# A change to a kernel

A Trainium2 kernel in raw Bass. Each change is traced through the code before it is run; then its result is given, and at the end why.

## The inputs

From the reference program:

~~~python
kernel_name = 'mk_conv_attn_hybrid_d4_conv_nchw512_r4_a5e32b'
~~~

The reference program's inputs, by name, type and shape:

~~~text
x: float32 [4, 128, 16, 16]
L0_conv_norm_gamma: float32 [128]
L0_conv_norm_beta: float32 [128]
L0_conv_wq: float32 [128, 128]
L0_conv_bq: float32 [128]
L0_conv_wk: float32 [128, 128]
L0_conv_bk: float32 [128]
L0_conv_wv: float32 [128, 128]
L0_conv_bv: float32 [128]
L0_conv_wp: float32 [128, 128]
L0_conv_bp: float32 [128]
L1_conv_squeeze_w: float32 [16, 128]
L1_conv_squeeze_b: float32 [16]
L1_conv_expand1x1_w: float32 [64, 16]
L1_conv_expand1x1_b: float32 [64]
L1_conv_expand3x3_w: float32 [64, 16, 3, 3]
L1_conv_expand3x3_b: float32 [64]
L2_attn_Wq: float32 [128, 128]
L2_attn_Wk: float32 [128, 128]
L2_attn_Wv: float32 [128, 128]
L2_attn_Wo: float32 [128, 128]
L2_ffn_weight: float32 [128, 128]
L2_ffn_bias: float32 [128]
L3_attn_W_K: float32 [8, 16, 128]
L3_attn_W_Q: float32 [8, 16, 128]
L3_attn_W_V: float32 [8, 16, 128]
L3_attn_W_O: float32 [128, 128]
L3_ffn_W_router: float32 [128, 8]
L3_ffn_W1: float32 [8, 128, 512]
L3_ffn_b1: float32 [8, 512]
L3_ffn_W2: float32 [8, 512, 128]
L3_ffn_b2: float32 [8, 128]
~~~

## The kernel

This version passes the check below. Parts that the changes do not touch are left out, as marked.

~~~python
from contextlib import ExitStack
import concourse.bass as bass
from concourse import mybir
ALU = mybir.AluOpType
ACT = mybir.ActivationFunctionType
AX = mybir.AxisListType
F32 = mybir.dt.float32
BF16 = mybir.dt.bfloat16
F32R = mybir.dt.float32r
U32 = mybir.dt.uint32
C = 128
B, HH, WW = 4, 16, 16
LANES = 2
T = HH * WW
TT = T // 128
NT = B * TT
HEADS, HD = 8, 16
HP = 32
HG = 4
SQ = 16
BAND_FROM = 64
PW = WW + 2
E, HID = 8, 512
HC = HID // 128
UNITS = 6
TOK = B * T
BLOCKS = 2 * E
RING = 4
PIECES = 4
NEG = -1e30
LARGEST = 3e38
ROUND = 1.5 * 2.0 ** 23
WIDTHS = dict(
# ... lines 34 to 38 left out
AT = {}
# ... lines 40 to 43 left out
PACKED = _at
FIRST = AT["wq"]
EARLY = AT["aq"]
GAMMA, BETA, BQ, BK, BV, BP, BSQ, BCONV = range(8)
def build(nc, x, packed, w1, w2, routes, out):
    with ExitStack() as ctx:
        attention_memory = ExitStack()
        def sb(name, shape, dt=F32, scope=ctx):
            return scope.enter_context(nc.sbuf_tensor(name, shape, dt))
        def each(name, shape, dt=F32, n=B, scope=ctx):
            return [sb(f"{name}{i}", shape, dt, scope) for i in range(n)]
        def sem(name):
            return ctx.enter_context(nc.semaphore(name))
        def sems(name, n=B):
            return [sem(f"{name}{i}") for i in range(n)]
        bank = [ctx.enter_context(nc.psum_tensor(f"bank{i}", [128, 512], F32)) for i in range(8)]
        two = [bank[4 * (n % 2) + 2 * (n // 2):][:2] for n in range(B)]
        lane = [bank[4 * (n % 2):][:4] for n in range(B)]
        h_bank = [lane[0][0], lane[0][1], lane[1][0], lane[1][1]]
        y_bank = [lane[0][3], lane[1][3]]
        r_bank = [h_bank[HC - 1], lane[0][2]]
        pk = sb("pk", [128, PACKED])
        def const(name, lo=0, hi=None):
            return pk[:, AT[name] + lo:AT[name] + (WIDTHS[name] if hi is None else hi)]
        def vec(i):
            return pk[:, AT["vecs"] + i:AT["vecs"] + i + 1]
        ident = const("ident")
        neghalf = sb("neghalf", [128, B])
        idle_work = sb("idle_work", [128, 512], BF16)
        bq_scaled = sb("bq_scaled", [128, 1])
        w_fold = sb("w_fold", [128, 128])
        b_fold = sb("b_fold", [128, 1])
        w_sum = sb("w_sum", [128, 2])
        w_mean = sb("w_mean", [128, 2])
        w_less = sb("w_less", [128, 128])
        w_eff = sb("w_eff", [128, 128])
        cmv = sb("cmv", [128, B, 2])
        csq = sb("csq", [128, B])
# ... lines 82 to 114 left out
        conv_memory = ExitStack()
        xs = each("xs", [128, T], scope=conv_memory)
        hn = each("hn", [128, T], scope=conv_memory)
        v0 = each("v0", [128, T], scope=conv_memory)
        x1 = each("x1", [128, T], scope=conv_memory)
        spad = each("spad", [96, HH + 2, PW], scope=conv_memory)
        conv_out = each("conv_out", [128, T], scope=conv_memory)
        conv_memory.close()
        w_hi += [sb(f"w_hi{e}", [128, 2, HID], F32R) for e in range(E // 2, E)]
        w_lo += [sb(f"w_lo{e}", [128, 2, HID], F32R) for e in range(E // 2, E)]
        prob = each("prob", [128, 2, 512], scope=attention_memory)
        probT = each("probT", [128, 2, 512], scope=attention_memory)
        early_prob = each("early_prob", [128, 512], n=2, scope=attention_memory)
        first_memory = ExitStack()
        q = each("q", [128, T], scope=first_memory)
        k = each("k", [128, T], scope=first_memory)
        first_memory.close()
        kM = each("kM", [128, HEADS, T], F32R, n=2, scope=attention_memory)
        rb = each("rb", [128, TT, HEADS, HD], n=2, scope=attention_memory)
        rT = each("rT", [128, T], n=2, scope=attention_memory)
        attnT = each("attnT", [128, TT, 128], n=2, scope=attention_memory)
        q_hi = each("q_hi", [128, 2, T], F32R, n=2, scope=attention_memory)
        q_lo = each("q_lo", [128, 2, T], F32R, n=2, scope=attention_memory)
        k_parts = each("k_parts", [128, 2, T], F32R, n=2, scope=attention_memory)
        attention_memory.close()
        hb = each("hb", [128, HC, 512], n=2)
        hhi = each("hhi", [128, HC, 512], F32R, n=2)
        hlo = each("hlo", [128, HC, 512], F32R, n=2)
        sb("outputs_of_attention", [128, 3 * 1024])
        yc = each("yc", [128, 512], n=2)
        comb_b = each("comb_b", [128, 512], n=RING)
        combT = sb("combT", [E, TOK])
        group_in = sem("group_in")
        consts_in, consts2_in, out_stored = (sem(n) for n in ("consts_in", "consts2_in", "out_stored"))
        x_in = sems("x_in")
        idle_work_ready = sem("idle_work_ready")
        w_in = sems("w_in", 2)
        dve_step, pool_pre, act_pre = sem("dve_step"), sem("pool_pre"), sem("act_pre")
# ... lines 153 to 173 left out
        s_full, max_ready, exp_done, pT_full, pT_ready = (
            sems(n) for n in ("s_full", "max_ready", "exp_done", "pT_full", "pT_ready"))
# ... lines 176 to 179 left out
        gap_ready, exp_gap, comb_ready, combT_full, combT_ready, routes_stored = (
            sem(n) for n in ("gap_ready", "exp_gap", "comb_ready", "combT_full", "combT_ready", "routes_stored"))
# ... lines 182 to 186 left out
        A_WQ, A_WK, A_WV, A_WO = ([const(f"{layer}{n}") for layer in "ac"] for n in "qkvo")
        A_MASK = [[const("band0"), const("band1")], [const("causal1", 128, 256), const("causal1")]]
        IS_LOW, SIGNED_SCALE = const("halves", 0, 1), const("halves", 1, 2)
        PAIRS = ((0, 1), (2, 3))
        LANE_NORMS = ((0, 0), (0, 1), (1, 0), (2, 0), (1, 1), (2, 1), (3, 0), (3, 1))
        LAST_NORM, LAST_ROUTES = 2, 6
        LAST_PARTS = (slice(0, 384), slice(384, 512))
        def normed(j, n):
            return LANE_NORMS.index((j, n // LANES)) + 1
        def passed(a, n):
            return a * (B // LANES) + n // LANES
        def earlier(a, n):
            return (a, n - LANES) if n >= LANES else (a - 1, n + LANES)
        def later(a, n):
            return (a, n + LANES) if n < LANES else (a + 1, n - LANES)
        def norm_bank(j, n):
            return (two[n][0], lane[n][2], lane[n][0], lane[n][2])[j]
        def logits_at(n):
            return lane[n][2][:, 0:TT * E]
        def other(n):
            return (n + 2) % B
        SCORE_BANKS = ((1, range(0, 2)), (0, range(0, 4)), (1, range(2, 4)),
                       (0, range(4, 8)), (1, range(4, 6)), (1, range(6, 8)))
        SECOND_HALF = next(u for u, (_, heads) in enumerate(SCORE_BANKS) if heads[0] >= HG)
        def unit_query(u):
            return SCORE_BANKS[u][0]
        def unit_heads(n, u):
            query, heads = SCORE_BANKS[u]
            return [h ^ (2 * (n % 2)) for h in heads] if query == 1 else list(heads)
        def prob_of(n, u):
            if unit_query(u) == 0:
                return early_prob[n % 2]
            return prob[n][:, sum(unit_query(v) for v in range(u)) % 2, :]
        def unit_keys(a, u):
            return slice(BAND_FROM if (a, unit_query(u)) == (0, 1) else 0, unit_width(u))
        def unit_width(u):
            return (unit_query(u) + 1) * 128
        def row(h):
            return HP * (h % HG) + HD * (h // HG)
        def opening_unit(n, r):
            return next(u for u in range(UNITS) if r in [h % HG for h in unit_heads(n, u)])
        def value_rows(n, kt, h):
            g, r = divmod(h, HG)
            return vh[n][:, kt, g * HG * HP + r * HP:g * HG * HP + (r + 1) * HP]
        def tiles(ap):
            return ap.rearrange("q (i c) -> q i c", i=TT)
        block = ctx.enter_context(nc.Block())
        @block.sync
        def _(sp):
# ... lines 236 to 239 left out
            def load_weights(e):
                raw = w_raw[e % 2]
                sp.dma_start(raw[:, 0, :], w1[e]).then_inc(w_in[e % 2], 16)
                sp.dma_start(raw[:, 1, :].rearrange("p (j c) -> p j c", j=HC),
                             w2[e].rearrange("(j p) c -> p j c", p=128)).then_inc(w_in[e % 2], 16)
            def load_gates(blk):
                h, e = divmod(blk, E)
                sp.dma_start(comb_b[blk % RING][:, :],
                             routes[e:e + 1, h * 512:(h + 1) * 512].to_broadcast([128, 512])
                             ).then_inc(comb_in[blk % RING], 16)
            def load_next_weights(e):
                sp.wait_ge(w_ready, PIECES * (e - 1))
                load_weights(e)
            def place_keys(a, n):
                l = n % 2
                sp.wait_ge(kM_zeroed[l], 1)
                sp.wait_ge(k_parts_ready[l], passed(a, n) + 1)
                for h in range(HG, HEADS):
                    rows = slice(HP * (h % HG), HP * (h % HG) + HP)
                    sp.dma_start(kM[l][rows, h, :].bitcast(F32), k_parts[l][rows, h // HG, :].bitcast(F32)
                                 ).then_inc(kM2_ready[l], 16)
# ... lines 261 to 292 left out
        def _(pool):
            G = nc.gpsimd
# ... lines 295 to 301 left out
            def zero_keys(l):
                if l == 0:
                    pool.wait_ge(s0_full, B)
                G.memset(kM[l][:, HG:HEADS, :].bitcast(F32), 0.0).then_inc(kM_zeroed[l], 1)
            zero_keys(1)
            def power(j, n):
                pool.wait_ge(ln_ve[n % 2], normed(j, n))
                G.tensor_tensor(rstd[n][:, :], mv[n][:, :, 1], neghalf[:, 0:TT], ALU.pow).then_inc(ln_rstd[n % 2], 1)
            def after_norm(j, n):
                pool.wait_ge(ln_h[n % 2], normed(j, n))
            def add_quantized(n):
                l, done = n % 2, n // 2
                pool.wait_ge(quantized[l], done + 1)
                y, z = fy[l], fz[l]
                G.tensor_tensor(z[:, :, :], z[:, :, :], y[:, :, :], ALU.subtract).then_inc(ffn_step[l], 1)
                pool.wait_ge(ffn_step[l], 2 * done + 1)
                G.tensor_tensor(z[:, :, :], z[:, :, :], y[:, :, :], ALU.add).then_inc(ffn_step[l], 1)
                pool.wait_ge(ffn_step[l], 2 * done + 2)
                G.tensor_tensor(t[n][:, :, :], t[n][:, :, :], z[:, :, :], ALU.add).then_inc(x3_ready[l], 1)
            def lower_tokens(n):
                cols = slice(n * T, (n + 1) * T)
                pool.wait_ge(lnT_ready[n % 2], normed(3, n))
                G.tensor_tensor(xlo[:, cols], hT[n][:, :], xhi[:, cols].bitcast(F32), ALU.subtract
                                ).then_inc(xlo_ready, 1)
            def masked_keys(a, n):
                pool.wait_ge(k_parts_ready[n % 2], passed(a, n) + 1)
                for h in unit_heads(n, 2):
                    last = G.tensor_scalar(kM[n % 2][:, h, :], k_parts[n % 2][:, 0, :].bitcast(F32),
                                           const("headmask", h, h + 1), 1.0, ALU.mult, ALU.mult)
                last.then_inc(kM_more_ready[n % 2], 1)
            for j in range(2):
                if j == 1:
                    zero_keys(0)
                for p, ns in enumerate(PAIRS):
                    pool.wait_ge(ve_ready, 2 * j + p + 1)
                    of = slice(ns[0], ns[-1] + 1)
                    G.tensor_tensor(grstd[:, of], gve[:, of], neghalf[:, of], ALU.pow).then_inc(rstd_ready, 1)
            def zero_unseen(n):
                pool.wait_ge(pT0_full, n + 1)
                G.memset(prob[n][:, 0:2, :].rearrange("q b (h k) -> q (b h) k", k=T)[:, :, 0:BAND_FROM], 0.0
                         ).then_inc(unseen_zeroed[n], 1)
            def split_weights(e, i):
                if i == 0:
                    pool.wait_ge(w_in[e % 2], 32 * (e // 2 + 1))
                if i == 0 and e >= E // 2:
                    pool.wait_ge(tok_full, B)
                layer, cols = i // 2, slice(i % 2 * 256, i % 2 * 256 + 256)
                G.tensor_copy(w_hi[e][:, layer, cols], w_raw[e % 2][:, layer, cols]).then_inc(w_upper, 1)
                pool.wait_ge(w_upper, e * PIECES + i + 1)
                G.tensor_tensor(w_lo[e][:, layer, cols], w_raw[e % 2][:, layer, cols],
                                w_hi[e][:, layer, cols].bitcast(F32), ALU.subtract).then_inc(w_ready, 1)
                pool.wait_ge(w_ready, e * PIECES + i + 1)
# ... lines 354 to 447 left out
        def _(act):
            act.dma_start(pk[:, 0:FIRST], packed[:, 0:FIRST]).then_inc(group_in, 16)
            act.dma_start(xs[B - 1][:, :], x[B - 1]).then_inc(x_in[B - 1], 16)
            act.wait_ge(group_in, 16)
            nc.scalar.activation(bq_scaled[:, :], vec(BQ), ACT.Copy, scale=float(C) ** -0.5).then_inc(act_pre, 1)
            act.wait_ge(act_pre, 1)
            act.wait_ge(pool_pre, 1 + 2 * B)
            def copy(dst, src, scale=1.0):
                return nc.scalar.activation(dst, src, ACT.Copy, scale=scale)
            def turned(j, n):
                act.wait_ge(lnT_full[n % 2], normed(j, n))
                if j == 3:
                    copy(xhi[:, n * T:(n + 1) * T], norm_bank(j, n)[:, 0:T])
                if j == 3:
                    copy(acc[:, n * T:(n + 1) * T], norm_bank(j, n)[:, T:2 * T])
                copy(hT[n][:, :], norm_bank(j, n)[:, 0:T]).then_inc(lnT_ready[n % 2], 1)
            def upper_keys(a, n):
                act.wait_ge(ak_full[n % 2], passed(a, n) + 1)
                copy(k_parts[n % 2][:, :, :], lane[n][1][:, :].rearrange("r (g t) -> r g t", g=2)
                     ).then_inc(k_hi_ready[n % 2], 1)
            def upper_queries(a, n):
                act.wait_ge(aq_full[n % 2], passed(a, n) + 1)
                if passed(a, n):
                    b, m = earlier(a, n)
                    act.wait_ge(s_full[m], (b + 1) * UNITS)
                copy(q_hi[n % 2][:, :, :], lane[n][0][:, :].rearrange("r (g t) -> r g t", g=2), SIGNED_SCALE
                     ).then_inc(q_hi_ready[n % 2], 1)
            def masked_keys(a, n):
                act.wait_ge(k_parts_ready[n % 2], passed(a, n) + 1)
                for h in unit_heads(n, 0):
                    last = copy(kM[n % 2][:, h, :], k_parts[n % 2][:, 0, :].bitcast(F32),
                                const("headmask", h, h + 1))
                last.then_inc(kM_ready[n % 2], 1)
            def exps(a, n, u):
                act.wait_ge(max_ready[n], a * UNITS + u + 1)
                if u >= 2:
                    act.wait_ge(pT_full[n], a * UNITS + u - 1)
                if a == 0 and u < 3 and unit_query(u) == 1:
                    act.wait_ge(unseen_zeroed[n], 1)
                width, keys = unit_width(u), unit_keys(a, u)
                for i, h in enumerate(unit_heads(n, u)):
                    of = slice(i * width + keys.start, i * width + keys.stop)
                    last = nc.scalar.activation(
                        prob_of(n, u)[:, of], lane[n][u % 2][:, of], ACT.Exp,
                        bias=negmax[n][:, unit_query(u), h:h + 1], scale=-1.0, accum_out=sums[n][:, unit_query(u), row(h) // HD:row(h) // HD + 1])
                last.then_inc(exp_done[n], 1)
            def probs_turned(a, n, u):
                act.wait_ge(pT_full[n], a * UNITS + u + 1)
                if u >= 2:
                    act.wait_ge(mixed[n % 2], passed(a, n) * UNITS + u - 1)
                copy(probT[n][:, u % 2, :], lane[n][2][:, :]).then_inc(pT_ready[n], 1)
            def exp_of_gap(h):
                act.wait_ge(gap_ready, h + 1)
                of = slice(h * NT // 2, (h + 1) * NT // 2)
                nc.scalar.activation(gap[:, of], gap[:, of], ACT.Exp).then_inc(exp_gap, 1)
            def turn_routes(h):
                act.wait_ge(combT_full, h + 1)
                copy(combT[:, h * 512:(h + 1) * 512], r_bank[h][0:E, :]).then_inc(combT_ready, 1)
# ... lines 506 to 517 left out
            def inverse_sums_turned(a, n):
                act.wait_ge(rT_full[n % 2], passed(a, n) + 1)
                copy(rT[n % 2][:, :], lane[n][2][:, 0:T]).then_inc(rT_ready[n % 2], 1)
            def first_queries(n):
                act.wait_ge(qk_full, n + 1)
                nc.scalar.activation(q[n][:, :], two[n][0][:, 0:T], ACT.Identity, bias=bq_scaled[:, :],
                                     scale=float(C) ** -0.5).then_inc(qk_ready, 1)
            def first_keys(n):
                act.wait_ge(qk_full, n + 1)
                nc.scalar.activation(k[n][:, :], two[n][0][:, T:2 * T], ACT.Identity, bias=vec(BK)
                                     ).then_inc(qk_ready, 1)
            def first_exps(n):
                act.wait_ge(max0_ready, n + 1)
                for i in range(TT):
                    last = nc.scalar.activation(
                        prob[n][:, 0, i * T:(i + 1) * T], two[n][0][:, i * T:(i + 1) * T], ACT.Exp,
                        bias=negmax[n][:, 0, i:i + 1], accum_out=sums[n][:, 0, i:i + 1])
                last.then_inc(exp0_done, 1)
            def first_probs_turned(n):
                act.wait_ge(pT0_full, n + 1)
                copy(probT[n][:, 0, :], two[n][1][:, :]).then_inc(pT0_ready, 1)
            def folded():
                act.wait_ge(fold_full, 1)
                copy(w_fold[:, :], two[1][1][:, 0:128])
                nc.scalar.activation(b_fold[:, :], two[1][1][:, 128:129], ACT.Identity, bias=vec(BP)
                                     ).then_inc(fold_ready, 1)
            def squeezed(n):
                act.wait_ge(sq_full, n + 1)
                for g in range(2):
                    last = nc.scalar.activation(
                        spad[n][32 * g:32 * g + 32, 1:HH + 1, 2 - g:2 - g + WW],
                        two[n][1][32 * g:32 * g + 32, 0:T].rearrange("c (y x) -> c y x", y=HH), ACT.Relu,
                        bias=vec(BSQ)[32 * g:32 * g + 32, :])
                last.then_inc(spad_ready, 1)
            def convolved(n):
                act.wait_ge(conv_full, n + 1)
                nc.scalar.activation(conv_out[n][:, :], two[n][0][:, 0:T], ACT.Relu, bias=vec(BCONV)
                                     ).then_inc(conv_ready, 1)
# ... lines 556 to 722 left out
        def _(pe):
            mm = nc.tensor.matmul
            def group_stats(j, p):
                pe.wait_ge(cs_ready, 2 * j + p + 1)
                ns = PAIRS[p]
                mm(two[ns[0]][1][:, 0:4], const("group"), cmv[:, ns[0]:ns[-1] + 1, :],
                   start=True, stop=True).then_inc(gs_ready, 1)
            def turn(j, n):
                pe.wait_ge(ln_h[n % 2], normed(j, n))
                if (j, n // 2) in ((0, 1), (1, 0), (1, 1), (3, 0)):
                    b, m = {0: (0, n - 2), 1: later(0, n), 3: (1, n + 2)}[j]
                    pe.wait_ge(pT_ready[m], b * UNITS + 1)
                if j == 2:
                    b, m = earlier(1, n)
                    pe.wait_ge(exp_done[m], b * UNITS + UNITS - 1)
                for i in range(TT):
                    last = nc.tensor.transpose(norm_bank(j, n)[:, i * 128:(i + 1) * 128], ht[n][:, i, :], ident)
                    if j == 3:
                        last = nc.tensor.transpose(norm_bank(j, n)[:, T + i * 128:T + (i + 1) * 128], t[n][:, i, :],
                                                   ident)
                last.then_inc(lnT_full[n % 2], 1)
            def product(j, n):
                pe.wait_ge(lnT_ready[n % 2], normed(j, n))
                if j == 1:
                    pe.wait_ge(w_eff_ready, 1)
                for i in range(TT):
                    if j == 1:
                        last = mm(lane[n][2][:, T + i * 128:T + (i + 1) * 128], hT[n][:, i * 128:(i + 1) * 128],
                                  w_eff[:, :], start=True, stop=True)
                    else:
                        last = mm(logits_at(n)[:, i * E:(i + 1) * E], hT[n][:, i * 128:(i + 1) * 128],
                                  const("router"), start=True, stop=True)
                last.then_inc((ffn_full if j == 1 else lg_full)[n % 2], 1)
            def project_keys(a, n):
                pe.wait_ge(lnT_ready[n % 2], normed(2 * a, n))
                if passed(a, n):
                    b, m = earlier(a, n)
                    pe.wait_ge(exp_done[m], (b + 1) * UNITS)
                for g in range(2):
                    last = mm(lane[n][1][:, g * T:(g + 1) * T], A_WK[a][:, g * 128:(g + 1) * 128], hT[n][:, :],
                              start=True, stop=True)
                last.then_inc(ak_full[n % 2], 1)
            def project_queries(a, n):
                pe.wait_ge(lnT_ready[n % 2], normed(2 * a, n))
                if passed(a, n):
                    b, m = earlier(a, n)
                    pe.wait_ge(exp_done[m], b * UNITS + UNITS - 1)
                for g in range(2):
                    last = mm(lane[n][0][:, g * T:(g + 1) * T], A_WQ[a][:, g * 128:(g + 1) * 128], hT[n][:, :],
                              start=True, stop=True)
                last.then_inc(aq_full[n % 2], 1)
            def values(a, n):
                pe.wait_ge(k_parts_ready[n % 2], passed(a, n) + 1)
                for i in range(TT):
                    last = mm(lane[n][1][:, i * 128:(i + 1) * 128], hT[n][:, i * 128:(i + 1) * 128], A_WV[a],
                              start=True, stop=True)
                last.then_inc(atv_full[n % 2], 1)
            def scores(a, n, u):
                if u == 0:
                    pe.wait_ge(q_lo_ready[n % 2], passed(a, n) + 1)
                if u == 0:
                    pe.wait_ge(kM_ready[n % 2], passed(a, n) + 1)
                if u == 1:
                    pe.wait_ge(kM_more_ready[n % 2], passed(a, n) + 1)
                if u == SECOND_HALF:
                    pe.wait_ge(kM2_ready[n % 2], HG * 16 * (passed(a, n) + 1))
                if u == 1:
                    pe.wait_ge(av_ready[n % 2], passed(a, n) + 1)
                if u >= 2:
                    pe.wait_ge(exp_done[n], a * UNITS + u - 1)
                width = unit_width(u)
                i, heads = unit_query(u), unit_heads(n, u)
                keys = unit_keys(a, u)
                dst = lane[n][u % 2][:, :].rearrange("q (h k) -> q h k", k=width)
                g = heads[0] // HG
                for part in (q_hi, q_lo):
                    last = mm(dst[:, :, keys], part[n % 2][:, g, i * 128:(i + 1) * 128],
                              kM[n % 2][:, heads[0]:heads[-1] + 1, keys],
                              start=(part is q_hi), stop=(part is q_lo), skip_group_check=True)
                last.then_inc(s_full[n], 1)
            def turn_probs(a, n, u):
                p = passed(a, n)
                pe.wait_ge(exp_done[n], a * UNITS + u + 1)
                if u > 0:
                    pe.wait_ge(pT_ready[n], a * UNITS + u)
                elif p:
                    pe.wait_ge(t_ready[n % 2], p)
                if u == 1:
# ... lines 811 to 814 left out
                for i in range(4):
                    last = nc.tensor.transpose(lane[n][2][:, i * 128:(i + 1) * 128],
                                               prob_of(n, u)[:, i * 128:(i + 1) * 128], ident)
                last.then_inc(pT_full[n], 1)
            def mix(a, ns, u):
                for n in ns:
                    p = passed(a, n)
                    pe.wait_ge(pT_ready[n], a * UNITS + u + 1)
                    if u == 0:
                        pe.wait_ge(av_ready[n % 2], p + 1)
# ... lines 825 to 832 left out
                for kt, i, n in products:
# ... lines 834 to 836 left out
                    at = (i * key_tiles + kt) * 128
                    last = mm(lane[n][3][HP * r:HP * r + HP, col:col + 128], value_rows(n, kt, h),
                              probT[n][:, u % 2, at:at + 128], start=(u == opening_unit(n, r) and kt == 0),
                              stop=(u, kt) == (UNITS - 1, key_tiles - 1), tile_position=(0, HP * r), skip_group_check=True)
                    if (kt, i) == (key_tiles - 1, 4 // key_tiles - 1):
                        last.then_inc(mixed[n % 2], 1)
            def turn_inverse_sums(a, n):
                pe.wait_ge(rb_ready[n % 2], passed(a, n) + 1)
                pe.wait_ge(pT_ready[n], (a + 1) * UNITS)
                for i in range(TT):
                    last = nc.tensor.transpose(lane[n][2][:, i * 128:(i + 1) * 128],
                                               rb[n % 2][:, i, :, :].rearrange("q h d -> q (h d)"), ident)
                last.then_inc(rT_full[n % 2], 1)
            def project_out(a, n):
                pe.wait_ge(attn_ready[n % 2], passed(a, n) + 1)
                for i in range(TT):
                    last = mm(lane[n][2][:, i * 128:(i + 1) * 128], attnT[n % 2][:, i, :], A_WO[a],
                              start=True, stop=True)
                last.then_inc(wo_full[n % 2], 1)
            def turn_routes(h):
                pe.wait_ge(comb_ready, h + 1)
                if h == 0:
                    pe.wait_ge(exp_done[3], 2 * UNITS)
                for i in range(NT // 2):
                    last = nc.tensor.transpose(r_bank[h][0:E, i * 128:(i + 1) * 128], comb[:, h * NT // 2 + i, :],
                                               ident)
                last.then_inc(combT_full, 1)
            def hidden(blk, chunks=range(HC)):
                h, e = divmod(blk, E)
                cols = slice(h * 512, (h + 1) * 512)
                if h == 0:
                    pe.wait_ge(w_ready, PIECES * (e + 1))
                if e == 0:
                    pe.wait_ge(xlo_ready, 2 * h + 2)
                for j in chunks:
                    if blk >= 1:
                        pe.wait_ge(h_ready, (blk - 1) * HC + j + 1)
                        if j % 2 == 0:
                            pe.wait_ge(hhi_ready[0], (blk - 1) * HC // 2 + j // 2 + 1)
                    elif j == HC - 1:
                        pe.wait_ge(combT_ready, 1)
                    else:
                        pe.wait_ge(exp_done[2 + j // 2], 2 * UNITS - 1 + j % 2)
                    chunk = slice(j * 128, (j + 1) * 128)
                    mm(h_bank[j][:, :], w_hi[e][:, 0, chunk], xhi[:, cols], start=True, stop=False)
                    mm(h_bank[j][:, :], w_hi[e][:, 0, chunk], xlo[:, cols], start=False, stop=False)
                    mm(h_bank[j][:, :], w_lo[e][:, 0, chunk], xhi[:, cols], start=False, stop=True).then_inc(h_full, 1)
            def down(blk, part=0, cols=slice(0, 512)):
                e, sums = blk % E, y_bank[(blk + part) % 2][:, cols]
                if blk >= 2:
                    pe.wait_ge(yc_ready, blk - 1 + part)
                for j in range(HC):
# ... lines 889 to 896 left out
            def keep_clock(free, times):
                for _ in range(times):
                    mm(free, idle_work[:, 0:128], idle_work[:, 0:free.shape[1]], start=True, stop=True)
            def first_project(n):
                pe.wait_ge(hn_ready, n + 1)
                mm(two[n][0][:, 0:T], const("wq"), hn[n][:, :], start=True, stop=True)
                mm(two[n][0][:, T:2 * T], const("wk"), hn[n][:, :], start=True, stop=True).then_inc(qk_full, 1)
            def first_values(n):
                pe.wait_ge(fold_ready, 1)
                for i in range(TT):
                    last = mm(two[n][1][:, i * 128:(i + 1) * 128], hn[n][:, i * 128:(i + 1) * 128], w_fold[:, :],
                              start=True, stop=True)
                last.then_inc(v_full, 1)
            def first_scores(n):
                pe.wait_ge(qk_ready, 2 * (n + 1))
                for i in range(TT):
                    last = mm(two[n][0][:, i * T:(i + 1) * T], q[n][:, i * 128:(i + 1) * 128], k[n][:, :],
                              start=True, stop=True)
                last.then_inc(s0_full, 1)
            def first_turn(n):
                pe.wait_ge(p0_ready, n + 1)
                pe.wait_ge(v_ready, n + 1)
                for kt in range(TT):
                    for i in range(TT):
                        last = nc.tensor.transpose(
                            two[n][1][:, kt * T + i * 128:kt * T + (i + 1) * 128],
                            prob[n][:, 0, i * T + kt * 128:i * T + (kt + 1) * 128], ident)
                last.then_inc(pT0_full, 1)
            def first_mix(n):
                pe.wait_ge(pT0_ready, n + 1)
                for kt in range(TT):
                    last = mm(two[n][0][:, 0:T], v0[n][:, kt * 128:(kt + 1) * 128],
                              probT[n][:, 0, kt * T:(kt + 1) * T], start=(kt == 0), stop=(kt == TT - 1))
                last.then_inc(av0_full, 1)
            def fold():
                mm(two[1][1][:, 0:128], const("wv"), const("wp"), start=True, stop=True)
                mm(two[1][1][:, 128:129], const("wp"), vec(BV), start=True, stop=True).then_inc(fold_full, 1)
            def turn_tokens(n):
                pe.wait_ge(x2_ready, n + 1)
                for i in range(TT):
                    last = nc.tensor.transpose(two[n][1][:, i * 128:(i + 1) * 128],
                                               x1[n][:, i * 128:(i + 1) * 128], ident)
                last.then_inc(tok_full, 1)
            def squeeze(n):
                pe.wait_ge(hn_ready, B + n + 1)
                mm(two[n][1][0:96, 0:T], const("squeeze"), hn[n][:, :], start=True, stop=True).then_inc(sq_full, 1)
            def convolve(n):
                pe.wait_ge(spad_ready, n + 1)
                pe.wait_ge(spad2_ready, n + 1)
                for dy in range(3):
                    last = mm(two[n][0][:, 0:T], const("conv")[0:96, dy * 128:(dy + 1) * 128],
                              spad[n][:, dy:dy + HH, 1:1 + WW], start=(dy == 0), stop=(dy == 2))
                last.then_inc(conv_full, 1)
            def weight_means():
                pe.wait_ge(w_sums_ready, 1)
                mm(two[0][1][:, 8:10], const("mean"), w_sum[:, :], start=True, stop=True).then_inc(w_means_ready, 1)
            rest_a = two[3][1][:, :]
            rest_b = two[0][0][:, :]
            pe.wait_ge(idle_work_ready, 1)
            keep_clock(rest_a, 8)
            pe.wait_ge(group_in, 16)
# ... lines 958 to 1202 left out
        def _(dve):
            V = nc.vector
            count = [0]
            done = {}
            def step(ins):
                count[0] += 1
                ins.then_inc(dve_step, 1)
                dve.wait_ge(dve_step, count[0])
            def mark(ins):
                count[0] += 1
                ins.then_inc(dve_step, 1)
                return count[0]
            def first_stats(j, n, src):
                if j == 0:
                    dve.wait_ge(x_in[n], 16)
                else:
                    dve.wait_ge(x1_ready, n + 1)
                done[n] = mark(V.bn_stats(stats[n][:, 0, 0:6], src[n][:, :]))
            def group_moments(j, p):
                ns = PAIRS[p]
                of = slice(ns[0], ns[-1] + 1)
                for n in ns:
                    dve.wait_ge(dve_step, done[n])
                    done[n] = mark(V.bn_aggr(cmv[:, n, :], stats[n][:, 0, 0:6]))
                dve.wait_ge(dve_step, done[ns[-1]])
                step(V.tensor_tensor(csq[:, of], cmv[:, of, 0], cmv[:, of, 0], ALU.mult))
                V.tensor_tensor(cmv[:, of, 1], cmv[:, of, 1], csq[:, of], ALU.add).then_inc(cs_ready, 1)
            def group_variance(j, p, eps):
                ns = PAIRS[p]
                of = slice(ns[0], ns[-1] + 1)
                dve.wait_ge(gs_ready, 2 * j + p + 1)
                step(V.tensor_copy(gmv[:, of, :], two[ns[0]][1][:, 0:4].rearrange("c (n s) -> c n s", n=2)))
                step(V.tensor_tensor(gsq[:, of], gmv[:, of, 0], gmv[:, of, 0], ALU.mult))
                V.scalar_tensor_tensor(gve[:, of], gmv[:, of, 1], eps, gsq[:, of], ALU.add, ALU.subtract
                                       ).then_inc(ve_ready, 1)
            def norm_variance(ns):
                done = {}
                for n in ns:
                    for i in range(TT):
                        last = V.bn_stats(stats[n][:, i, 0:6], t[n][:, i, :])
                    done[n] = mark(last)
                for n in ns:
                    dve.wait_ge(dve_step, done[n])
                    for i in range(TT):
                        last = V.bn_aggr(mv[n][:, i, :], stats[n][:, i, :])
                    last.then_inc(ln_ve[n % 2], 1)
            def norm(j, n):
                dve.wait_ge(ln_rstd[n % 2], normed(j, n))
                for i in range(TT):
                    last = V.tensor_scalar(ht[n][:, i, :], t[n][:, i, :], mv[n][:, i, 0:1], rstd[n][:, i:i + 1],
                                           ALU.subtract, ALU.mult)
                last.then_inc(ln_h[n % 2], 1)
            def lower_keys(a, n):
                dve.wait_ge(k_hi_ready[n % 2], passed(a, n) + 1)
                parts = k_parts[n % 2][:, :, :]
                V.scalar_tensor_tensor(parts, lane[n][1][:, :].rearrange("r (g t) -> r g t", g=2), IS_LOW,
                                       parts.bitcast(F32), ALU.mult, ALU.subtract).then_inc(k_parts_ready[n % 2], 1)
            def lower_queries(a, n):
                dve.wait_ge(q_hi_ready[n % 2], passed(a, n) + 1)
                V.scalar_tensor_tensor(q_lo[n % 2][:, :, :], lane[n][0][:, :].rearrange("r (g t) -> r g t", g=2),
                                       SIGNED_SCALE, q_hi[n % 2][:, :, :].bitcast(F32), ALU.mult, ALU.subtract
                                       ).then_inc(q_lo_ready[n % 2], 1)
            def masked_keys(a, n):
                dve.wait_ge(k_parts_ready[n % 2], passed(a, n) + 1)
                first = unit_heads(n, 0)[0]
                heads = slice(first, first + 2)
                shape = [128, 2, T]
                V.tensor_tensor(kM[n % 2][:, heads, :],
                                k_parts[n % 2][:, 0:1, :].bitcast(F32).to_broadcast(shape),
                                const("headmask")[:, heads].unsqueeze(2).to_broadcast(shape), ALU.mult
                                ).then_inc(kM_ready[n % 2], 1)
            def copy_values(a, n):
                dve.wait_ge(atv_full[n % 2], passed(a, n) + 1)
                halves = vh[n][:, :, :].rearrange("k t (g x) -> k (t g) x", g=2)[:, :, 0:HG * HP]
                V.tensor_copy(halves.rearrange("k s (r p) -> k s r p", p=HP)[:, :, :, 0:HD],
                              lane[n][1][:, 0:T].rearrange("k (s r d) -> k s r d", r=HG, d=HD)).then_inc(av_ready[n % 2], 1)
            def largest(a, n, u):
                dve.wait_ge(s_full[n], a * UNITS + u + 1)
                i, width, keys = unit_query(u), unit_width(u), unit_keys(a, u)
                for at, h in enumerate(unit_heads(n, u)):
                    of = slice(at * width + keys.start, at * width + keys.stop)
                    scored = lane[n][u % 2][:, of]
                    last = V.tensor_tensor_reduce(
                        out=scored, in0=scored, in1=A_MASK[a][i][:, keys], scale=-1.0, scalar=LARGEST,
                        op0=ALU.add, op1=ALU.min, accum_out=negmax[n][:, i, h:h + 1])
                last.then_inc(max_ready[n], 1)
            def best_experts(h):
                for ready in lg_ready:
                    dve.wait_ge(ready, h + 1)
                of = slice(h * NT // 2, (h + 1) * NT // 2)
                for i in range(h * NT // 2, (h + 1) * NT // 2):
                    last = V.max(top[:, i, :], lg[:, i, :])
                step(last)
                V.tensor_tensor(gap[:, of], top[:, of, 1], top[:, of, 0], ALU.subtract).then_inc(gap_ready, 1)
                for i in range(h * NT // 2, (h + 1) * NT // 2):
                    last = V.max_index(topi[:, i, :], top[:, i, :], lg[:, i, :])
                step(last)
                step(V.tensor_copy(topf[:, of, :], topi[:, of, 0:2]))
            def gates(h):
                of = slice(h * NT // 2, (h + 1) * NT // 2)
                shape = [128, NT // 2, E]
                def wide(ap):
                    return ap.unsqueeze(2).to_broadcast(shape)
                iota = const("iota").unsqueeze(1).to_broadcast(shape)
                dve.wait_ge(exp_gap, h + 1)
                step(V.tensor_scalar(den[:, of], gap[:, of], 1.0, None, ALU.add))
                step(V.reciprocal(gate[:, of, 0], den[:, of]))
                step(V.tensor_tensor(gate[:, of, 1], gap[:, of], gate[:, of, 0], ALU.mult))
                V.tensor_tensor(comb[:, of, :], iota, wide(topf[:, of, 0]), ALU.is_equal)
                step(V.tensor_tensor(oneh[:, of, :], iota, wide(topf[:, of, 1]), ALU.is_equal))
                V.tensor_tensor(comb[:, of, :], comb[:, of, :], wide(gate[:, of, 0]), ALU.mult)
                step(V.tensor_tensor(oneh[:, of, :], oneh[:, of, :], wide(gate[:, of, 1]), ALU.mult))
                V.tensor_tensor(comb[:, of, :], comb[:, of, :], oneh[:, of, :], ALU.add).then_inc(comb_ready, 1)
            def split_hidden(blk, chunks=range(HC)):
                if blk >= 2 and chunks[0] == 0:
                    dve.wait_ge(y_full, blk - 1)
                if blk == 0 and chunks[0] == 0:
                    for n in PAIRS[1]:
                        dve.wait_ge(pT_full[n], 2 * UNITS)
                for j in chunks:
                    dve.wait_ge(h_ready, blk * HC + j + 1)
# ... lines 1324 to 1328 left out
            def copy_probs(a, n, u):
                dve.wait_ge(pT_full[n], a * UNITS + u + 1)
                if u >= 2:
                    dve.wait_ge(mixed[n % 2], passed(a, n) * UNITS + u - 1)
                V.tensor_copy(probT[n][:, u % 2, :], lane[n][2][:, :]).then_inc(pT_ready[n], 1)
            def add_bias(n):
                dve.wait_ge(ffn_full[n % 2], n // 2 + 1)
                V.tensor_tensor(fy[n % 2][:, :, :], tiles(lane[n][2][:, T:2 * T]), tiles(const("fb")),
                                ALU.add).then_inc(ffn_copied[n % 2], 1)
            def quantized_variance(n):
                dve.wait_ge(x3_ready[n % 2], n // 2 + 1)
                norm_variance([n])
            def inverse_sums(a, n):
                dve.wait_ge(exp_done[n], (a + 1) * UNITS)
                step(V.reciprocal(rinv[n][:, :, :], sums[n][:, :, :]))
                V.tensor_copy(rb[n % 2][:, :, :, :], rinv[n][:, :, :].unsqueeze(3).to_broadcast([128, TT, HEADS, HD])
                              ).then_inc(rb_ready[n % 2], 1)
            def normalize(a, n):
                dve.wait_ge(rT_ready[n % 2], passed(a, n) + 1)
                dve.wait_ge(mixed[n % 2], (passed(a, n) + 1) * UNITS)
                V.tensor_tensor(attnT[n % 2][:, :, :], lane[n][3][:, 0:T].rearrange("d (n q) -> d n q", n=TT),
                                rT[n % 2][:, :].rearrange("d (n q) -> d n q", n=TT), ALU.mult).then_inc(attn_ready[n % 2], 1)
            def add_attention(a, n):
                l, p = n % 2, passed(a, n)
                dve.wait_ge(wo_full[l], p + 1)
                V.tensor_tensor(t[n][:, :, :], tiles(lane[n][2][:, 0:T]), t[n][:, :, :], ALU.add
                                ).then_inc(t_ready[l], 1)
                dve.wait_ge(t_ready[l], p + 1)
            def quantize(n):
                dve.wait_ge(ffn_copied[n % 2], n // 2 + 1)
                y, z = fy[n % 2], fz[n % 2]
                step(V.tensor_scalar(z[:, :, :], y[:, :, :], -1.0, 1.0, ALU.max, ALU.min))
                step(V.tensor_scalar(z[:, :, :], z[:, :, :], 7.0, ROUND, ALU.mult, ALU.add))
                V.tensor_scalar(z[:, :, :], z[:, :, :], ROUND, 1.0 / 7.0,
                                ALU.subtract, ALU.mult).then_inc(quantized[n % 2], 1)
            def logits(n):
                dve.wait_ge(lg_full[n % 2], n // 2 + 1)
                V.tensor_copy(lg[:, n * TT:(n + 1) * TT, :],
                              logits_at(n).rearrange("q (i e) -> q i e", i=TT)).then_inc(lg_ready[n % 2], 1)
            def affine(p):
                dve.wait_ge(rstd_ready, p + 1)
                for n in PAIRS[p]:
                    done[n] = mark(V.tensor_tensor(ga[:, n:n + 1], grstd[:, n:n + 1], vec(GAMMA), ALU.mult))
                for n in PAIRS[p]:
                    dve.wait_ge(dve_step, done[n])
                    done[n] = mark(V.scalar_tensor_tensor(gb[:, n:n + 1], gmv[:, n, 0:1], ga[:, n:n + 1], vec(BETA),
                                                          ALU.mult, ALU.subtract))
            def normed_input(n):
                dve.wait_ge(dve_step, done[n])
                V.tensor_scalar(hn[n][:, :], xs[n][:, :], ga[:, n:n + 1], gb[:, n:n + 1],
                                ALU.mult, ALU.subtract).then_inc(hn_ready, 1)
            def first_values(n):
                dve.wait_ge(v_full, n + 1)
                V.tensor_copy(v0[n][:, :], two[n][1][:, 0:T]).then_inc(v_ready, 1)
            def first_largest(n):
                dve.wait_ge(s0_full, n + 1)
                V.tensor_reduce(negmax[n][:, 0, 0:TT], two[n][0][:, :].rearrange("q (i k) -> q i k", i=TT),
                                AX.X, ALU.max, negate=True).then_inc(max0_ready, 1)
            def first_probs(n):
                dve.wait_ge(exp0_done, n + 1)
                step(V.reciprocal(rinv[n][:, 0, 0:TT], sums[n][:, 0, 0:TT]))
                for i in range(TT):
                    last = V.tensor_scalar(prob[n][:, 0, i * T:(i + 1) * T], prob[n][:, 0, i * T:(i + 1) * T],
                                           rinv[n][:, 0, i:i + 1], None, ALU.mult)
                last.then_inc(p0_ready, 1)
            def first_residual(n):
                dve.wait_ge(av0_full, n + 1)
                V.scalar_tensor_tensor(x1[n][:, :], two[n][0][:, 0:T], b_fold[:, :], xs[n][:, :], ALU.add, ALU.add
                                       ).then_inc(x1_ready, 1)
            def normed_residual(n):
                dve.wait_ge(rstd_ready, 2 + n // 2 + 1)
                V.tensor_scalar(hn[n][:, :], x1[n][:, :], gmv[:, n, 0:1], grstd[:, n:n + 1],
                                ALU.subtract, ALU.mult).then_inc(hn_ready, 1)
            def weight_sums():
                dve.wait_ge(consts2_in, 16)
                V.tensor_reduce(w_sum[:, 0:1], const("fw"), AX.X, ALU.add)
                V.tensor_reduce(w_sum[:, 1:2], const("fw"), AX.X, ALU.add, apply_absolute_value=True
                                ).then_inc(w_sums_ready, 1)
            def weight_means():
                dve.wait_ge(w_means_ready, 1)
                V.tensor_copy(w_mean[:, :], two[0][1][:, 8:10]).then_inc(w_mean_read, 1)
            def squeezed(n):
                if n == 0:
                    dve.wait_ge(pool_pre, 1 + 2 * B)
                dve.wait_ge(sq_full, n + 1)
                V.tensor_scalar(spad[n][64:96, 1:HH + 1, 0:WW],
                                two[n][1][64:96, 0:T].rearrange("c (y x) -> c y x", y=HH), vec(BSQ)[64:96, :], 0.0,
                                ALU.add, ALU.max).then_inc(spad2_ready, 1)
            def second_residual(n):
                dve.wait_ge(conv_ready, n + 1)
                V.tensor_tensor(x1[n][:, :], x1[n][:, :], conv_out[n][:, :], ALU.add).then_inc(x2_ready, 1)
            def tokens(ns):
                for n in ns:
                    dve.wait_ge(tok_full, n + 1)
                    done[n] = mark(V.tensor_copy(t[n][:, :, :], tiles(two[n][1][:, 0:T])))
                for n in ns:
                    dve.wait_ge(dve_step, done[n])
            V.memset(idle_work[:, :], 0.0).then_inc(idle_work_ready, 1)
            first_stats(0, 0, xs)
            first_stats(0, 1, xs)
            group_moments(0, 0)
            first_stats(0, 2, xs)
            first_stats(0, 3, xs)
            dve.wait_ge(group_in, 16)
            group_variance(0, 0, 1e-6)
            group_moments(0, 1)
            affine(0)
# ... lines 1436 to 1636 left out
            def weigh(blk, cols=slice(0, 512), part=0):
                dve.wait_ge(y_full, blk + 1 + part)
                dve.wait_ge(comb_in[blk % RING], 16 * (blk // RING + 1))
                V.scalar_tensor_tensor(yc[blk % 2][:, cols], y_bank[(blk + part) % 2][:, cols],
                                       const("b2", blk % E, blk % E + 1), comb_b[blk % RING][:, cols],
                                       ALU.add, ALU.mult).then_inc(yc_ready, 1)
            def add_up(blk, cols=slice(0, 512), weighed=0):
                dve.wait_ge(yc_ready, weighed or blk + 1)
                h = blk // E
                if blk % E == 0:
                    for l in range(LANES):
                        dve.wait_ge(lnT_ready[l], normed(3, 2 * h + l))
                sums_at = acc[:, h * 512 + cols.start:h * 512 + cols.stop]
                V.tensor_tensor(sums_at, sums_at, yc[blk % 2][:, cols], ALU.add).then_inc(acc_ready, 1)
# ... lines 1651 to 1673 left out
def kernel(**inputs):
# ... lines 1675 to 1679 left out
    def paired_rows(w):
        return w.reshape(2, HG, HD, 128).transpose(1, 0, 2, 3).reshape(128, 128)
    def twice(w):
        return np.repeat(w.reshape(128, HEADS, 1, HD), 2, axis=2).reshape(128, 256)
# ... lines 1684 to 1698 left out
    def mask(valid):
        return np.where(valid, 0.0, NEG).astype(f32)
# ... lines 1701 to 1704 left out
    parts = dict(
# ... lines 1706 to 1712 left out
        fw=a["L2_ffn_weight"], fb=np.tile(a["L2_ffn_bias"][None, :], (128, 2)),
# ... lines 1714 to 1719 left out
        iota=np.tile(np.arange(8, dtype=f32)[None, :], (128, 1)),
# ... lines 1721 to 1729 left out
    ins = [nc.dram_tensor(n, v.shape, F32, kind="ExternalInput").ap() for n, v in arrays.items()]
    out = nc.dram_tensor("out", (B, C, T), F32, kind="ExternalOutput").ap()
    routes = nc.dram_tensor("routes", (E, TOK), F32, kind="Internal").ap()
# ... lines 1733 to 1736 left out
~~~

## The check

Each version is built for the chip and then run in the instruction-level simulator with its race detector on. The run must end, and the outputs must be finite and agree with the reference within bounds. A version can fail by a data race, a semaphore race, a deadlock, NaN or inf, wrong values, a read of memory that it has not written, or a refusal by the build. The simulator fills memory that was never written with NaN and refuses most reads of bytes that still belong to an earlier tile.

## Change 1, to the kernel above

~~~diff
--- before.py
+++ after.py
@@ -69,7 +69,6 @@
             return pk[:, AT["vecs"] + i:AT["vecs"] + i + 1]
         ident = const("ident")
         neghalf = sb("neghalf", [128, B])
-        idle_work = sb("idle_work", [128, 512], BF16)
         bq_scaled = sb("bq_scaled", [128, 1])
         w_fold = sb("w_fold", [128, 128])
         b_fold = sb("b_fold", [128, 1])
@@ -136,6 +135,8 @@
         q_hi = each("q_hi", [128, 2, T], F32R, n=2, scope=attention_memory)
         q_lo = each("q_lo", [128, 2, T], F32R, n=2, scope=attention_memory)
         k_parts = each("k_parts", [128, 2, T], F32R, n=2, scope=attention_memory)
+        masked = each("masked", [128, 2, 512], n=2, scope=attention_memory)
+        idle_work = masked[0][:, 0, 0:256].bitcast(BF16)
         attention_memory.close()
         hb = each("hb", [128, HC, 512], n=2)
         hhi = each("hhi", [128, HC, 512], F32R, n=2)
@@ -488,7 +489,7 @@
                 for i, h in enumerate(unit_heads(n, u)):
                     of = slice(i * width + keys.start, i * width + keys.stop)
                     last = nc.scalar.activation(
-                        prob_of(n, u)[:, of], lane[n][u % 2][:, of], ACT.Exp,
+                        prob_of(n, u)[:, of], masked[n % 2][:, u % 2, of], ACT.Exp,
                         bias=negmax[n][:, unit_query(u), h:h + 1], scale=-1.0, accum_out=sums[n][:, unit_query(u), row(h) // HD:row(h) // HD + 1])
                 last.then_inc(exp_done[n], 1)
             def probs_turned(a, n, u):
@@ -734,7 +735,7 @@
                     pe.wait_ge(pT_ready[m], b * UNITS + 1)
                 if j == 2:
                     b, m = earlier(1, n)
-                    pe.wait_ge(exp_done[m], b * UNITS + UNITS - 1)
+                    pe.wait_ge(max_ready[m], b * UNITS + UNITS - 1)
                 for i in range(TT):
                     last = nc.tensor.transpose(norm_bank(j, n)[:, i * 128:(i + 1) * 128], ht[n][:, i, :], ident)
                     if j == 3:
@@ -757,7 +758,7 @@
                 pe.wait_ge(lnT_ready[n % 2], normed(2 * a, n))
                 if passed(a, n):
                     b, m = earlier(a, n)
-                    pe.wait_ge(exp_done[m], (b + 1) * UNITS)
+                    pe.wait_ge(max_ready[m], (b + 1) * UNITS)
                 for g in range(2):
                     last = mm(lane[n][1][:, g * T:(g + 1) * T], A_WK[a][:, g * 128:(g + 1) * 128], hT[n][:, :],
                               start=True, stop=True)
@@ -766,7 +767,7 @@
                 pe.wait_ge(lnT_ready[n % 2], normed(2 * a, n))
                 if passed(a, n):
                     b, m = earlier(a, n)
-                    pe.wait_ge(exp_done[m], b * UNITS + UNITS - 1)
+                    pe.wait_ge(max_ready[m], b * UNITS + UNITS - 1)
                 for g in range(2):
                     last = mm(lane[n][0][:, g * T:(g + 1) * T], A_WQ[a][:, g * 128:(g + 1) * 128], hT[n][:, :],
                               start=True, stop=True)
@@ -789,7 +790,7 @@
                 if u == 1:
                     pe.wait_ge(av_ready[n % 2], passed(a, n) + 1)
                 if u >= 2:
-                    pe.wait_ge(exp_done[n], a * UNITS + u - 1)
+                    pe.wait_ge(max_ready[n], a * UNITS + u - 1)
                 width = unit_width(u)
                 i, heads = unit_query(u), unit_heads(n, u)
                 keys = unit_keys(a, u)
@@ -856,7 +857,7 @@
             def turn_routes(h):
                 pe.wait_ge(comb_ready, h + 1)
                 if h == 0:
-                    pe.wait_ge(exp_done[3], 2 * UNITS)
+                    pe.wait_ge(max_ready[3], 2 * UNITS)
                 for i in range(NT // 2):
                     last = nc.tensor.transpose(r_bank[h][0:E, i * 128:(i + 1) * 128], comb[:, h * NT // 2 + i, :],
                                                ident)
@@ -876,7 +877,7 @@
                     elif j == HC - 1:
                         pe.wait_ge(combT_ready, 1)
                     else:
-                        pe.wait_ge(exp_done[2 + j // 2], 2 * UNITS - 1 + j % 2)
+                        pe.wait_ge(max_ready[2 + j // 2], 2 * UNITS - 1 + j % 2)
                     chunk = slice(j * 128, (j + 1) * 128)
                     mm(h_bank[j][:, :], w_hi[e][:, 0, chunk], xhi[:, cols], start=True, stop=False)
                     mm(h_bank[j][:, :], w_hi[e][:, 0, chunk], xlo[:, cols], start=False, stop=False)
@@ -1278,12 +1279,17 @@
                               lane[n][1][:, 0:T].rearrange("k (s r d) -> k s r d", r=HG, d=HD)).then_inc(av_ready[n % 2], 1)
             def largest(a, n, u):
                 dve.wait_ge(s_full[n], a * UNITS + u + 1)
+                if u >= 2:
+                    dve.wait_ge(exp_done[n], a * UNITS + u - 1)
+                elif passed(a, n):
+                    b, m = earlier(a, n)
+                    dve.wait_ge(exp_done[m], b * UNITS + UNITS - 1 + u)
                 i, width, keys = unit_query(u), unit_width(u), unit_keys(a, u)
                 for at, h in enumerate(unit_heads(n, u)):
                     of = slice(at * width + keys.start, at * width + keys.stop)
                     scored = lane[n][u % 2][:, of]
                     last = V.tensor_tensor_reduce(
-                        out=scored, in0=scored, in1=A_MASK[a][i][:, keys], scale=-1.0, scalar=LARGEST,
+                        out=masked[n % 2][:, u % 2, of], in0=scored, in1=A_MASK[a][i][:, keys], scale=-1.0, scalar=LARGEST,
                         op0=ALU.add, op1=ALU.min, accum_out=negmax[n][:, i, h:h + 1])
                 last.then_inc(max_ready[n], 1)
             def best_experts(h):
@@ -1423,7 +1429,7 @@
                     done[n] = mark(V.tensor_copy(t[n][:, :, :], tiles(two[n][1][:, 0:T])))
                 for n in ns:
                     dve.wait_ge(dve_step, done[n])
-            V.memset(idle_work[:, :], 0.0).then_inc(idle_work_ready, 1)
+            V.memset(idle_work, 0.0).then_inc(idle_work_ready, 1)
             first_stats(0, 0, xs)
             first_stats(0, 1, xs)
             group_moments(0, 0)
~~~

### Trace

1. The hunks in order.
 - `idle_work` loses its own [128,512] BF16 buffer (1 KiB per partition).
 - `masked` is added, 2 × [128,2,512] F32, in `attention_memory`. `idle_work` becomes a BF16 view of the first 1 KiB of `masked[0]`.
 - `exps` reads `masked[n % 2][:, u % 2, of]` instead of PSUM.
 - Six PE places (`turn` j==2, `project_keys`, `project_queries`, `scores`, `turn_routes`, `hidden`) wait on `max_ready` instead of `exp_done`, with the same counts.
 - `largest` gains `exp_done` waits and writes `masked` instead of back into the bank.
 - The memset takes the view.

2. Operands. `tensor_tensor_reduce` reads one PSUM tensor and one SBUF mask, and writes F32 to SBUF. The Trainium skill's PSUM page allows VectorE at most one PSUM tensor input, and there is one. The view `masked[0][:, 0, 0:256].bitcast(BF16)` has 512 BF16 columns, enough for `idle_work[:, 0:128]` and `idle_work[:, 0:free.shape[1]]` with 512 columns.

3. Bytes written against bytes read. For a=0, u=0: query 1, width 256, keys 64..256, two heads, so `of` is 64..256 and 320..512. `exps` builds the same slices from the same helpers, in the same head order. For u=1: query 0, width 128, four heads, all 512 columns. For u=5: slot 1, two heads of width 256. No column is read that `largest` did not write. RAW is closed by `act.wait_ge(max_ready[n], a * UNITS + u + 1)`, whose increment sits on the last reduce of the unit.

4. Can `largest` overwrite a slot before its exp has read it? At u=2 it writes slot 0, last read by exp unit 0. The wait is `exp_done[n]` ≥ a*6+1, which is unit 0 done. At u=5 it is ≥ a*6+4, units 0 to 3 done, slot 1 last used by unit 3. Across passes, n=2 in a=0 follows (0,0): u=0 waits `exp_done[0]` ≥ 5, so unit 4 (slot 0) is done; u=1 waits ≥ 6, so unit 5 is done. For (1,0) the earlier pass is (0,2), again 5 and 6. For (1,3) it is (1,1), waiting 11 and 12. All slots are covered.

5. Do the new DVE waits make a cycle? Before the change `scores` u≥2 already waited `exp_done[n]` ≥ a*6+u-1 and `largest` waited for its `s_full`. For u=0 `project_queries` carried `b * UNITS + UNITS - 1`, and for u=1 `project_keys` carried `(b + 1) * UNITS`. So each new DVE condition was already a precondition of the same `largest`. The waits moved from PE to DVE without adding a dependency that the DVE stream did not have. No deadlock arises from them.

6. Are the banks free when PE writes them? Bank `lane[n][u % 2]` is now read last by `largest`, not by `exps`.
 - `scores` u=2: `max_ready` ≥ a*6+1, unit 0 reduced.
 - `project_queries`, bank 0: ≥ b*6+5, unit 4 reduced. `project_keys`, bank 1: ≥ b*6+6, unit 5 reduced.
 - `turn` j==2 uses `lane[n][0]`: unit 4 is covered.
 - `hidden(0)`: j=0 is `lane[0][0]` with `max_ready[2]` ≥ 11; j=1 is `lane[0][1]` with ≥ 12; j=2 is `lane[1][0]` with `max_ready[3]` ≥ 11.
 - `turn_routes(0)` uses `lane[1][1]` with `max_ready[3]` ≥ 12.
 ScalarE no longer reads score banks. Its projection reads stay ordered through `q_lo_ready` and `k_parts_ready`.

7. Did the old PE waits also protect SBUF? `turn_probs` has its own `exp_done` wait. `split_hidden` block 0 still waits `pT_full[n]` ≥ 12 for n=2,3, which implies all exps. `k_parts` and `kM` are rewritten only after PE's in-order project matmuls, which follow earlier scores. `upper_queries` keeps its `s_full` wait. Nothing depended on the weakened half in the printed lines.

8. Addresses, from the base of `prob`: `prob` 0-16 KiB, `probT` 16-32, `early_prob` 32-36, `kM` 36-52, `rb` 52-54, `rT` 54-56, `attnT` 56-58, `q_hi` 58-62, `q_lo` 62-66, `k_parts` 66-70, `masked[0]` 70-74, `masked[1]` 74-78. The later layout: `hb` 0-16, `hhi` 16-32, `hlo` 32-48, padding 48-60, `yc` 60-64, `comb_b` 64-72, `combT` 72-76. So `comb_b[3]` now lies on `masked[0]` slot 0, and `combT` on `masked[0]` slot 1 and `masked[1]` slot 0.

9. Can `combT` be written over live scores? `turn_routes(0)` on PE now waits only for the reduces. The writer, `copy(combT[...])`, is on ScalarE, as are all the exps. The skill's TensorE page gives ScalarE a strict FIFO queue. In the passing version `combT_full` needed `exp_done[3]` ≥ 12, so ScalarE must issue that copy after every exp of n=3, or it would have hung. DVE's writes to those slots precede the exps by `max_ready`. For n=2 the relative ScalarE order is in left-out lines; likely, not proved.

10. `comb_b[3]` is filled by DMA from `routes`, whose data comes from `combT` after `combT_ready`. That puts it behind the ScalarE copy and so behind the same exps. The `routes_stored` wait itself is in left-out lines.

11. Does anything read `idle_work` once `masked[0]` carries scores? The first overwrite is `largest(0, 0, 0)`, after `s_full[0]`. Any `keep_clock` issued before `scores(0, 0, 0)` is ordered by PE's program order; one issued later could race. The printed call is at the start, `keep_clock(rest_a, 8)`, after `idle_work_ready`. The names `rest_a` (bank 7) and `rest_b` (bank 0) are first-phase names, and bank 0 is a score bank afterwards. The remaining calls are left out.

12. Does an early buffer share bytes with the view? `q` and `k` lie at 36-44 KiB. The conv buffers take about 25 KiB, under the 32 KiB of late `w_hi`/`w_lo` below `prob`. No overlap.

13. Space. The region's peak goes from 76 to 78 KiB and `idle_work` gives back 1 KiB, so growth is 1 KiB. The full total cannot be formed because `WIDTHS` is left out.

14. Weighing. No printed line gives a failure. The riskiest new access is DVE's write into `masked` across passes, closed by `dve.wait_ge(exp_done[m], b * UNITS + UNITS - 1 + u)`. What is left is a late `keep_clock` reading the shared view, which could be a data race, and a small space risk. The forecast is a pass.

Verdict before the run: it passes the check (chance of passing: 77 in 100).

### Result

The version failed with a data race.

~~~text
RaceCondition: Single-core race (core 0)
WRITE(combT) without proper synchronization with prior op READ(masked0) which is Activation instruction #247, but this WRITE is only synchronized with Activation instructions through #244.
Prior Instruction I-920 : ACT Activation wait:S[pT_full2]>=10 out=[dt.float32@prob2_set+512:[[1024, 128], [1, 256]], dt.float32@sums2_set+13:[[16, 128], [1, 1]]] in=[dt.float32@masked0_set+512:[[1024, 128], [1, 256]], dt.float32@negmax2_set+14:[[16, 128], [1, 1]], -1, 0] func=ActivationFunctionType.Exp 
Current Instruction I-926 : ACT Activation wait:S[combT_full]>=1 out=[dt.float32@combT_set:[[1024, 8], [1, 512]]] in=[dt.float32@bank5_set:[[512, 8], [1, 512]], 0, 1, 0] func=ActivationFunctionType.Copy  update:S[combT_ready]++1
~~~

## Trying a fix

Instruction I-926, the Copy into `combT`, may write bytes that I-920 still reads. Its `pT_full2`>=10 is 6+5-1, so I-920 belongs to `exps(1, 2, 5)`; `masked0`+512 is slot 1, 72 to 74 KiB past the base of `prob`, exactly the first 2 KiB of `combT`. Both run on ScalarE, but issue order does not prove that the read is complete: #247 stands against #244. What set it off is that `masked[0]` slot 1 now lies under `combT`, while `combT_full` can rise before the exps end. The second half of `combT` shares `masked[1]` slot 0, read by `exps(1, 3, 4)`. A repair can put both images' exps before the `combT` write. Waiting in ScalarE's `turn_routes` does so and leaves PE the earlier release of the score bank.

~~~diff
--- before.py
+++ after.py
@@ -504,4 +504,7 @@
             def turn_routes(h):
                 act.wait_ge(combT_full, h + 1)
+                if h == 0:
+                    for n in PAIRS[1]:
+                        act.wait_ge(exp_done[n], 2 * UNITS)
                 copy(combT[:, h * 512:(h + 1) * 512], r_bank[h][0:E, :]).then_inc(combT_ready, 1)
             def hidden(blk, chunks=range(HC)):
~~~

Twelve increments of `exp_done[2]` and `exp_done[3]` cover every exp that reads `masked`, so both halves of `combT` become free. I-920 precedes I-926, and the old PE wait already needed all exps of image 3 before this copy, so a deadlock is unlikely. No bytes are added. `comb_b[3]` likely inherits the order through `combT_ready` and the stored routes. The remaining risk is a later reuse of `masked` whose ordering rests on left-out lines. Chance of passing: 86 in 100.

The patched version passed the check.

The run confirms the patch in the simulator; it was not run on a chip. The two waits cure the fault: each half of `combT` is written after the exps that read its bytes. The wait on `exp_done[3]` is not needed for the first copy, since those exps read only `masked[1]`, whose slot 0 lies under the second half. So the first copy did not need both images' exps, only those of image 2. Both `exp_done` waits in PE's `turn_routes` may be another place, but that form was not run and its safety from deadlock rests on left-out lines. The single run does not test the waits apart.

## Why change 1 failed

The rule comes from the message: order on the ACT queue alone does not count as completion. Before the change the attention buffers ended at 70 KiB, below `combT`, so no exp read its bytes.

Chip harm is not run and unclear. The Trainium skill's TensorE page calls ScalarE a strict FIFO, yet its ScalarE page has back-to-back ACTIVATEs overlap by ≈ 93 ns.

The trace in hindsight. Step 9 went wrong. It found the right bytes and the right pair of operations, then closed the question with "gives ScalarE a strict FIFO queue". That is issue order; it assumed without checking that the race detector takes it for completion. The printed code had the clue: `step` in DVE waits on its own `dve_step`, and `act.wait_ge(act_pre, 1)` follows an ACT instruction, so this kernel orders accesses on one engine by semaphore.

Step 7's "Nothing depended on the weakened half" asked only what the old waits protected. It missed that the new `masked[0]` makes a reuse under `combT`, which needs the completion of `exps(1, 2, 5)`. Step 14's "No printed line gives a failure" fell with step 9, and the access it called riskiest, DVE's write into `masked` across passes, is not the one in the message.

Step 10 leaned on the same FIFO argument for `comb_b[3]`. Step 9 also left the n=2 order open; the message places the exp before the copy. The late `keep_clock` suspicion of step 11 was no reported fault, and the patched version keeps the same view of `masked[0]`.

To carry over. When a completion wait is weakened or a buffer is added to a reused region, work out which later tensors cover the bytes concerned, then require a wait or an explicit drain that puts the completion of the last accesses before the new writer, even where both are on ScalarE.
